# A change to a kernel

A Trainium2 kernel in Tile for eight cores. Each change is traced through the code before it is run; then its result is given, and at the end why.

## The inputs

From the reference program:

~~~python
kernel_name = 'mk_conv_preact_d2_conv_nchw256_49dd4a'
~~~

The reference program's inputs, by name, type and shape, before any split over the cores:

~~~text
x: bfloat16 [8, 256, 56, 56]
L0_conv_weight: bfloat16 [256, 2304]
L1_conv_qkv_w: bfloat16 [768, 256]
L1_conv_proj_w: bfloat16 [256, 512]
L1_conv_bn_gamma: bfloat16 [256]
L1_conv_bn_beta: bfloat16 [256]
L1_conv_bn_mean: bfloat16 [256]
L1_conv_bn_var: bfloat16 [256]
~~~

## The kernel

This version passes the check below. Lines that stand in the diff are not repeated here, as marked.

~~~python
import numpy as np
import ml_dtypes
from concourse import mybir, bass
from concourse.libnrt import PhysicalAddress, logical_to_physical_core_id
import concourse.replica_groups as rg
BF = mybir.dt.bfloat16
F32 = mybir.dt.float32
A = mybir.AluOpType
AF = mybir.ActivationFunctionType
ET = mybir.EngineType
NCORE = 8
TOK = 3136
H = 56
NW = 196
def input_shard_spec():
    return {"x": (("core_a", "core_b", "hbm"), None, None, None)}
def _consts():
    p = np.arange(128)
    win, i, j = p // 16, (p // 4) % 4, p % 4
    same = win[:, None] == win[None, :]
    near = (abs(i[:, None] - i[None, :]) <= 2) & (abs(j[:, None] - j[None, :]) <= 2)
    ident = np.eye(128)
    pool = (same & near) * 0.04
    h4 = (p % 32) // 8
    hm = (h4[:, None] == (np.arange(32) // 8)[None, :]) * 1.0
    h16 = p // 8
    e = np.zeros((128, 2, 32))
    for gg in range(2):
        e[p, gg, gg * 16 + h16] = 1.0
    sel = np.zeros((128, 2, 2, 2, 128))
    for s in range(2):
# ... lines 32 to 42 stand in the diff
    V, S, G, T = nc.vector, nc.scalar, nc.gpsimd, nc.tensor
    PSUM = bass.MemoryType.PSUM
# ... lines 45 to 66 stand in the diff
        Pm = cb[:, 128:256]
# ... lines 68 to 135 stand in the diff
                        for oh in range(2):
# ... lines 137 to 156 stand in the diff
                    pc = ps.tile([128, 448], F32, name="pc", tag="s")
                    n = 0
                    for kh in range(2):
                        for tp in range(9):
                            dy, dx = tp // 3, tp % 3
                            T.matmul(
                                pc[:].rearrange("p (h w) -> p h w", w=H),
                                lhsT=convT[:, kh, tp, oh * 128:(oh + 1) * 128],
                                rhs=xp[:, kh, 8 * k + dy:8 * k + dy + 8, dx + 1:dx + 57],
                                start=n == 0, stop=n == 17,
                            )
                            n += 1
                    dst = x1w[:, oh, k * 448:(k + 1) * 448].rearrange("p (s w i j) -> p s i w j", s=2, w=14, i=4)
                    for s in range(2):
                        V.tensor_tensor(
                            dst[:, s],
                            pc[:, s * 224:(s + 1) * 224].rearrange("p (i w j) -> p i w j", i=4, j=4),
                            xs[:, oh, k * 448 + s * 224:k * 448 + (s + 1) * 224].rearrange("p (i w j) -> p i w j", i=4, j=4),
# ... lines 175 to 353 stand in the diff
~~~

## The check

Each version is built for the chip and then run in the instruction-level simulator with its race detector on. The run must end, and the outputs must be finite and agree with the reference within bounds. A version can fail by a data race, a semaphore race, a deadlock, NaN or inf, wrong values, a read of memory that it has not written, or a refusal by the build. The simulator fills memory that was never written with NaN and refuses most reads of bytes that still belong to an earlier tile. Tile gives a tile its slot at its first write; tiles of one tag take their slots in the order in which the code first writes them, while other ready work may be reordered; a deadlock over slots is found when the kernel is built.

## Change 1, to the kernel above

~~~diff
--- before.py
+++ after.py
@@ -32,11 +32,11 @@
         for gg in range(2):
             for hf in range(2):
                 sel[32 * (2 * s + hf) + 16 * gg + h16, s, gg, hf, p] = 1.0
-    bf = np.concatenate([ident, pool, hm, e.reshape(128, -1), sel.reshape(128, -1)], 1)
+    ind = (win[:, None] == np.arange(8)[None, :]) * 1.0
+    bf = np.concatenate([ident, pool, hm, e.reshape(128, -1), sel.reshape(128, -1), ind], 1)
     gmat = (p[:, None] // 8 == p[None, :] // 8) / 8.0
-    par = np.stack([(win % 2 == 0), (win % 2 == 1)], 1) * 1.0
     eps = np.tile(np.array([1e-5, 1e-15]), (128, 1))
-    f32 = np.concatenate([gmat, par, eps], 1)
+    f32 = np.concatenate([gmat, eps], 1)
     return bf.astype(ml_dtypes.bfloat16), f32.astype(np.float32)
 def kernel(tc, ins, outs):
     nc = tc.nc
@@ -45,22 +45,21 @@
     cb_np, cf_np = _consts()
     cb_d = nc.inline_tensor(cb_np, name="cb")
     cf_d = nc.inline_tensor(cf_np, name="cf")
-    out_v = outs[0].rearrange("b (t p) h w -> b p t (h w)", p=128)
+    out_v = outs[0].rearrange("b (t p) h w -> p b t (h w)", p=128)
     vfix = float(0.04 / np.float32(ml_dtypes.bfloat16(0.04)))
-    chunks = [(512 * k, min(512, TOK - 512 * k)) for k in range(7)]
+    CH = 256
+    chunks = [(t, min(CH, TOK - t)) for t in range(0, TOK, CH)]
+    nch = len(chunks)
     done = [(t + n) // 224 for t, n in chunks]
-    groups = [(0 if k == 0 else done[k - 1], done[k]) for k in range(7)]
-    with (
-        tc.tile_pool(name="const", bufs=1) as cp,
-        tc.tile_pool(name="ps", bufs=4, space=PSUM) as ps,
-        tc.tile_pool(name="ps4", bufs=1, space=PSUM) as ps4,
-    ):
-        rcv = [
-            [cp.tile([128, 2, (b - a) * 224], BF, name=f"rcv{r}_{k}") for k, (a, b) in enumerate(groups)]
-            for r in range(1, NCORE)
-        ]
+    send_at = [1, 3, 5, 7, 9, 11, 12]
+    groups, prev = [], 0
+    for k in send_at:
+        groups.append((prev, done[k]))
+        prev = done[k]
+    with tc.tile_pool(name="const", bufs=1) as cp:
+        rcv = [cp.tile([128, 7, 2, (b - a) * 224], BF, name=f"rcv{k}") for k, (a, b) in enumerate(groups)]
         osb = [cp.tile([128, 2, (b - a) * 224], BF, name=f"osb{k}") for k, (a, b) in enumerate(groups)]
-        shared = [t[:] for row in rcv for t in row]
+        shared = [t[:] for t in rcv]
         cb = cp.tile([128, cb_np.shape[1]], BF, name="cbt")
         cf = cp.tile([128, cf_np.shape[1]], F32, name="cft")
         ident, IP = cb[:, 0:128], cb[:, 0:256]
@@ -68,68 +67,94 @@
         hm = cb[:, 256:288]
         Em = cb[:, 288:352].rearrange("p (g m) -> p g m", g=2)
         Sel = cb[:, 352:1376].rearrange("p (s g h m) -> p s g h m", s=2, g=2, h=2)
-        gmat, par = cf[:, 0:128], cf[:, 128:130]
-        eps_gn, eps_den = cf[:, 130:131], cf[:, 131:132]
-        convT = cp.tile([128, 2, 9, 256], BF, name="convT")
+        ind = cb[:, 1376:1384]
+        gmat = cf[:, 0:128]
+        eps_gn, eps_den = cf[:, 128:129], cf[:, 129:130]
         qkvT = cp.tile([128, 2, 768], BF, name="qkvT")
         projT = cp.tile([128, 4, 256], BF, name="projT")
         bias = cp.tile([128, 2], F32, name="bias")
         x1w = cp.tile([128, 2, TOK], BF, name="x1w")
-        x1n = cp.tile([128, 2, TOK], BF, name="x1n")
-        def group_norm_coeffs(stats, nst, pool, nm):
-            mv = pool.tile([128, 2], F32, name=f"mv{nm}")
-            V.bn_aggr(mv[:], stats)
-            me = pool.tile([128, 2], F32, name=f"me{nm}")
-            V.tensor_copy(me[:, 0:1], mv[:, 0:1])
-            V.scalar_tensor_tensor(me[:, 1:2], mv[:, 0:1], mv[:, 0:1], mv[:, 1:2], op0=A.mult, op1=A.add)
-            pg = ps.tile([128, 512], F32, name="pg", tag="s")
-            T.matmul(pg[:, 0:2], lhsT=gmat, rhs=me[:], start=True, stop=True)
-            gm = pool.tile([128, 2], F32, name=f"gm{nm}")
-            V.tensor_copy(gm[:], pg[:, 0:2])
-            nv = pool.tile([128, 1], F32, name=f"nv{nm}")
-            V.scalar_tensor_tensor(nv[:], gm[:, 0:1], gm[:, 0:1], gm[:, 1:2], op0=A.mult, op1=A.subtract)
-            lv = pool.tile([128, 1], F32, name=f"lv{nm}")
-            S.activation(lv[:], nv[:], AF.Ln, bias=eps_gn, scale=-1.0)
-            rn = pool.tile([128, 2], F32, name=f"rn{nm}")
-            S.activation(rn[:, 0:1], lv[:], AF.Exp, scale=-0.5)
-            V.scalar_tensor_tensor(rn[:, 1:2], gm[:, 0:1], -1.0, rn[:, 0:1], op0=A.mult, op1=A.mult)
-            return rn
-        with tc.tile_pool(name="p1", bufs=1) as p1:
+        vbd = [cp.tile([128, 2, 4, 512], BF, name=f"vbd{i}") for i in range(2)]
+        qbd = [cp.tile([128, 4, 4, CH], BF, name=f"qbd{i}") for i in range(2)]
+        with tc.tile_pool(name="p1", bufs=1) as p1, tc.tile_pool(name="ps", bufs=8, space=PSUM) as ps:
             xs = p1.tile([128, 2, TOK], BF, name="xs")
             xp = p1.tile([128, 2, 58, 60], BF, name="xp")
             wsb = p1.tile([128, 2, 2304], BF, name="wsb")
             qsb = p1.tile([128, 6, 256], BF, name="qsb")
             pw = p1.tile([128, 2, 512], BF, name="pw")
             bn = p1.tile([128, 4, 2], BF, name="bn")
+            convT = p1.tile([128, 2, 9, 256], BF, name="convT")
+            junk = p1.tile([128, 1], F32, name="junk")
             xv = ins["x"][0].rearrange("(t p) h w -> p t (h w)", p=128)
+            wv = ins["L0_conv_weight"].rearrange("(t p) f -> p t f", p=128)
+            HX = 1792
+            nc.sync.dma_start(out=xs[:, 0, 0:HX], in_=xv[:, 0, 0:HX])
             nc.scalar.dma_start(out=cf[:], in_=cf_d[:, :])
-            nc.scalar.dma_start(out=cb[:], in_=cb_d[:, :])
-            wv = ins["L0_conv_weight"].rearrange("(t p) f -> p t f", p=128)
-            for t in range(2):
-                nc.sync.dma_start(out=wsb[:, t], in_=wv[:, t])
-            for t in range(2):
-                nc.sync.dma_start(out=xs[:, t, 0:1792], in_=xv[:, t, 0:1792])
-                nc.sync.dma_start(out=xs[:, t, 1792:], in_=xv[:, t, 1792:])
+            nc.sync.dma_start(out=xs[:, 1, 0:HX], in_=xv[:, 1, 0:HX])
+            nc.scalar.dma_start(out=cb[:, 0:128], in_=cb_d[:, 0:128])
+            nc.sync.dma_start(out=xs[:, 0, HX:], in_=xv[:, 0, HX:])
+            nc.sync.dma_start(out=xs[:, 1, HX:], in_=xv[:, 1, HX:])
+            for kh in range(2):
+                nc.sync.dma_start(out=wsb[:, :, kh * 1152:(kh + 1) * 1152], in_=wv[:, :, kh * 1152:(kh + 1) * 1152])
+            nc.sync.dma_start(out=cb[:, 128:], in_=cb_d[:, 128:])
             qv = ins["L1_conv_qkv_w"].rearrange("(g h t d) c -> t g h d c", g=2, h=16, t=3)
             for t in range(3):
                 for g in range(2):
-                    nc.scalar.dma_start(out=qsb[:, t * 2 + g, :], in_=qv[t, g])
-            nc.scalar.dma_start(out=pw[:], in_=ins["L1_conv_proj_w"].rearrange("(t p) f -> p t f", p=128))
+                    nc.sync.dma_start(out=qsb[:, t * 2 + g, :], in_=qv[t, g])
+            nc.sync.dma_start(out=pw[:], in_=ins["L1_conv_proj_w"].rearrange("(t p) f -> p t f", p=128))
             for q, nm in enumerate(["gamma", "beta", "mean", "var"]):
-                nc.scalar.dma_start(out=bn[:, q, :], in_=ins[f"L1_conv_bn_{nm}"].rearrange("(t p) -> p t", p=128))
+                nc.sync.dma_start(out=bn[:, q, :], in_=ins[f"L1_conv_bn_{nm}"].rearrange("(t p) -> p t", p=128))
             for t in range(2):
                 G.memset(xp[:, t, 0, :], 0.0)
                 G.memset(xp[:, t, 57, :], 0.0)
                 G.memset(xp[:, t, 1:57, 0:2], 0.0)
                 G.memset(xp[:, t, 1:57, 58:60], 0.0)
+            for t in vbd + qbd:
+                G.memset(t[:].rearrange("p a b c -> p (a b c)"), 0.0)
+            def coeffs(me, nm):
+                pg = ps.tile([128, 512], F32, name="pg", tag="s")
+                T.matmul(pg[:, 0:2], lhsT=gmat, rhs=me, start=True, stop=True)
+                gm = cp.tile([128, 2], F32, name=f"gm{nm}")
+                V.tensor_copy(gm[:], pg[:, 0:2])
+                nv = cp.tile([128, 1], F32, name=f"nv{nm}")
+                V.scalar_tensor_tensor(nv[:], gm[:, 0:1], gm[:, 0:1], gm[:, 1:2], op0=A.mult, op1=A.subtract)
+                lv = cp.tile([128, 1], F32, name=f"lv{nm}")
+                S.activation(lv[:], nv[:], AF.Ln, bias=eps_gn, scale=-1.0)
+                rn = cp.tile([128, 2], F32, name=f"rn{nm}")
+                S.activation(rn[:, 0:1], lv[:], AF.Exp, scale=-0.5)
+                V.scalar_tensor_tensor(rn[:, 1:2], gm[:, 0:1], -1.0, rn[:, 0:1], op0=A.mult, op1=A.mult)
+                return rn
+            def aggregate(stats, nm):
+                mv = cp.tile([128, 2], F32, name=f"mv{nm}")
+                V.bn_aggr(mv[:], stats)
+                me = cp.tile([128, 2], F32, name=f"me{nm}")
+                V.tensor_copy(me[:, 0:1], mv[:, 0:1])
+                V.scalar_tensor_tensor(me[:, 1:2], mv[:, 0:1], mv[:, 0:1], mv[:, 1:2], op0=A.mult, op1=A.add)
+                return me
+            S.activation(junk[:], eps_gn, AF.Ln, bias=eps_gn)
+            st1 = p1.tile([128, 2, 7, 6], F32, name="st1")
+            sq = p1.tile([128, 2], F32, name="sq")
+            scr = p1.tile([128, HX], BF, name="scr")
+            S.activation(scr[:], xs[:, 1, 0:HX], AF.Copy, accum_out=sq[:, 0:1])
+            S.activation(scr[:], xs[:, 1, 0:HX], AF.Square, accum_out=sq[:, 1:2])
+            for k in range(7):
+                V.bn_stats(st1[:, 0, k], xs[:, 0, k * 448:(k + 1) * 448])
+            me0 = aggregate(st1[:, 0], "a0")
+            rn1 = [coeffs(me0[:], "a0")]
+            for k in range(4, 7):
+                V.bn_stats(st1[:, 1, k], xs[:, 1, k * 448:(k + 1) * 448])
+            me1 = aggregate(st1[:, 1, 4:7], "a1")
+            V.tensor_scalar(me1[:], me1[:], 3.0 / 7.0, None, op0=A.mult)
+            V.scalar_tensor_tensor(me1[:], sq[:], 1.0 / TOK, me1[:], op0=A.mult, op1=A.add)
+            rn1.append(coeffs(me1[:], "a1"))
             evac = [0]
             def copy_out(dst, src):
                 evac[0] += 1
                 if evac[0] % 2:
+                    S.activation(dst, src, AF.Copy)
+                else:
                     V.tensor_copy(dst, src)
-                else:
-                    S.activation(dst, src, AF.Copy)
-            for kh in range(2):
+            def conv_weights(kh):
                 for tp in range(0, 9, 3):
                     pt = ps.tile([128, 3, 2, 128], BF, name="pt", tag="s")
                     for dt_ in range(3):
@@ -137,20 +162,48 @@
                             wt = wsb[:, oh].rearrange("p (c k) -> p k c", k=9)[:, tp + dt_, kh * 128:(kh + 1) * 128]
                             T.transpose(pt[:, dt_, oh], wt, ident)
                     copy_out(convT[:, kh, tp:tp + 3, :].rearrange("p k o -> p (k o)"), pt[:].rearrange("p k t o -> p (k t o)"))
-            st1 = p1.tile([128, 2, 7, 6], F32, name="st1")
-            rn1 = []
-            for t in range(2):
-                for k in range(7):
-                    V.bn_stats(st1[:, t, k], xs[:, t, k * 448:(k + 1) * 448])
-                rn1.append(group_norm_coeffs(st1[:, t], 7, p1, f"a{t}"))
-            for k in range(7):
+            def normalise(t, r0, r1):
+                dst = xp[:, t, 1 + r0:1 + r1, 2:58]
+                src = xs[:, t, r0 * 56:r1 * 56].rearrange("p (h w) -> p h w", w=H)
+                if t == 0:
+                    V.tensor_scalar(dst, src, rn1[t][:, 0:1], rn1[t][:, 1:2], op0=A.mult, op1=A.add)
+                else:
+                    S.activation(dst, src, AF.Identity, bias=rn1[t][:, 1:2], scale=rn1[t][:, 0:1])
+            normalise(0, 0, 9)
+            conv_weights(0)
+            normalise(1, 0, 9)
+            conv_weights(1)
+            for a in range(9, 56, 8):
                 for t in range(2):
-                    dst = xp[:, t, 1 + 8 * k:9 + 8 * k, 2:58]
-                    src = xs[:, t, k * 448:(k + 1) * 448].rearrange("p (h w) -> p h w", w=H)
-                    if t == 0:
-                        V.tensor_scalar(dst, src, rn1[t][:, 0:1], rn1[t][:, 1:2], op0=A.mult, op1=A.add)
-                    else:
-                        S.activation(dst, src, AF.Identity, bias=rn1[t][:, 1:2], scale=rn1[t][:, 0:1])
+                    normalise(t, a, min(a + 8, 56))
+            def qkv_proj_weights():
+                bnf = p1.tile([128, 4, 2], F32, name="bnf")
+                V.tensor_copy(bnf[:], bn[:])
+                lb = p1.tile([128, 2], F32, name="lb")
+                S.activation(lb[:], bnf[:, 3, :], AF.Ln, bias=eps_gn)
+                inv = p1.tile([128, 2], F32, name="inv")
+                S.activation(inv[:], lb[:], AF.Exp, scale=-0.5)
+                V.tensor_tensor(inv[:], inv[:], bnf[:, 0, :], op=A.mult)
+                mi = p1.tile([128, 2], F32, name="mi")
+                V.tensor_tensor(mi[:], bnf[:, 2, :], inv[:], op=A.mult)
+                V.tensor_tensor(bias[:], bnf[:, 1, :], mi[:], op=A.subtract)
+                pws = p1.tile([128, 2, 4, 4, 32], BF, name="pws")
+                for t in range(2):
+                    V.tensor_scalar(
+                        pws[:, t].rearrange("p c g m -> p g c m"),
+                        pw[:, t].rearrange("p (g c m) -> p g c m", g=4, c=4),
+                        inv[:, t:t + 1], None, op0=A.mult,
+                    )
+                pt = ps.tile([128, 4, 2, 128], BF, name="ptp", tag="s")
+                for c in range(4):
+                    for oh in range(2):
+                        T.transpose(pt[:, c, oh], pws[:, oh, c].rearrange("p g m -> p (g m)"), ident)
+                copy_out(projT[:].rearrange("p c o -> p (c o)"), pt[:].rearrange("p c t o -> p (c t o)"))
+                for kh in range(2):
+                    pt = ps.tile([128, 6, 128], BF, name="ptq", tag="s")
+                    for q in range(6):
+                        T.transpose(pt[:, q], qsb[:, q, kh * 128:(kh + 1) * 128], ident)
+                    copy_out(qkvT[:, kh], pt[:].rearrange("p q o -> p (q o)"))
             st2 = p1.tile([128, 2, 7, 6], F32, name="st2")
             for k in range(7):
                 for oh in range(2):
@@ -175,179 +228,220 @@
                             op=A.add,
                         )
                     V.bn_stats(st2[:, oh, k], x1w[:, oh, k * 448:(k + 1) * 448])
-            bnf = p1.tile([128, 4, 2], F32, name="bnf")
-            V.tensor_copy(bnf[:], bn[:])
-            lb = p1.tile([128, 2], F32, name="lb")
-            S.activation(lb[:], bnf[:, 3, :], AF.Ln, bias=eps_gn)
-            inv = p1.tile([128, 2], F32, name="inv")
-            S.activation(inv[:], lb[:], AF.Exp, scale=-0.5)
-            V.tensor_tensor(inv[:], inv[:], bnf[:, 0, :], op=A.mult)
-            mi = p1.tile([128, 2], F32, name="mi")
-            V.tensor_tensor(mi[:], bnf[:, 2, :], inv[:], op=A.mult)
-            V.tensor_tensor(bias[:], bnf[:, 1, :], mi[:], op=A.subtract)
-            pws = p1.tile([128, 2, 4, 4, 32], BF, name="pws")
-            for t in range(2):
-                V.tensor_scalar(
-                    pws[:, t].rearrange("p c g m -> p g c m"),
-                    pw[:, t].rearrange("p (g c m) -> p g c m", g=4, c=4),
-                    inv[:, t:t + 1], None, op0=A.mult,
-                )
-            pt = ps.tile([128, 4, 2, 128], BF, name="ptp", tag="s")
-            for c in range(4):
-                for oh in range(2):
-                    src = pws[:, oh, c].rearrange("p g m -> p (g m)")
-                    T.transpose(pt[:, c, oh], src, ident)
-            copy_out(projT[:].rearrange("p c o -> p (c o)"), pt[:].rearrange("p c t o -> p (c t o)"))
-            for kh in range(2):
-                pt = ps.tile([128, 6, 128], BF, name="ptq", tag="s")
-                for q in range(6):
-                    T.transpose(pt[:, q], qsb[:, q, kh * 128:(kh + 1) * 128], ident)
-                copy_out(qkvT[:, kh], pt[:].rearrange("p q o -> p (q o)"))
-            rn2 = [group_norm_coeffs(st2[:, t], 7, cp, f"b{t}") for t in range(2)]
-            for a, b in ((0, 512), (512, 1536), (1536, TOK)):
-                for t in range(2):
-                    V.tensor_scalar(x1n[:, t, a:b], x1w[:, t, a:b], rn2[t][:, 0:1], rn2[t][:, 1:2], op0=A.mult, op1=A.add)
-            for t in range(2):
-                V.tensor_scalar(x1w[:, t], x1w[:, t], bias[:, t:t + 1], None, op0=A.add)
+                if k == 2:
+                    qkv_proj_weights()
+            rn2 = [coeffs(aggregate(st2[:, t], f"b{t}")[:], f"b{t}") for t in range(2)]
         with (
             tc.tile_pool(name="p2", bufs=2) as p2,
-            tc.collective(replica_groups=[list(range(NCORE))], shared_outs=shared, sems=7) as cc,
+            tc.tile_pool(name="pbig", bufs=3, space=PSUM) as pb,
+            tc.tile_pool(name="psml", bufs=2, space=PSUM) as ps,
+            tc.collective(replica_groups=[list(range(NCORE))], shared_outs=shared, sems=len(groups)) as cc,
         ):
-            v33 = [p2.tile([128, 2, 8, 33], BF, name=f"v33_{i}", bufs=1) for i in range(3)]
-            for t in v33:
-                G.memset(t[:, :, :, 32:33], 1.0)
-            blk = 0
-            for ck, (c0, cn) in enumerate(chunks):
-                qT = p2.tile([128, 2, 2, 512], BF, name="qT")
-                qz = p2.tile([128, 2, 2, 512], BF, name="qz")
-                qn = p2.tile([128, 2, 2, 512], BF, name="qn")
-                kvs = []
-                for b0 in range(0, cn, 128):
-                    bn_ = min(128, cn - b0)
-                    nw = bn_ // 16
-                    nr = bn_ // 32
-                    t0 = c0 + b0
-                    vv = v33[blk % 3]
-                    blk += 1
-                    pqk = ps.tile([128, 512], F32, name="pqk", tag="s")
-                    pv = ps.tile([128, 512], F32, name="pv", tag="s")
+            def big(nm):
+                return pb.tile([128, 1024], F32, name=nm, tag="b")
+            def small(nm):
+                return ps.tile([128, 512], F32, name=nm, tag="s")
+            st = [dict() for _ in chunks]
+            def blocks(i):
+                return [(b, min(128, chunks[i][1] - 128 * b)) for b in range((chunks[i][1] + 127) // 128)]
+            def norm(i):
+                t0, n = chunks[i]
+                xn = st[i]["xn"] = p2.tile([128, 2, CH], BF, name="xn")
+                for t in range(2):
+                    V.tensor_scalar(xn[:, t, 0:n], x1w[:, t, t0:t0 + n], rn2[t][:, 0:1], rn2[t][:, 1:2], op0=A.mult, op1=A.add)
+                for t in range(2):
+                    V.tensor_scalar(x1w[:, t, t0:t0 + n], x1w[:, t, t0:t0 + n], bias[:, t:t + 1], None, op0=A.add)
+            def qkv(i):
+                xn = st[i]["xn"]
+                raw = st[i]["raw"] = p2.tile([128, 2, 1024], BF, name="raw")
+                for b, m in blocks(i):
+                    pq = big("pqkv")
                     for kh in range(2):
-                        T.matmul(pqk[0:bn_], lhsT=x1n[:, kh, t0:t0 + bn_], rhs=qkvT[:, kh, 0:512], start=kh == 0, stop=kh == 1)
-                        T.matmul(pv[0:bn_, 0:256], lhsT=x1n[:, kh, t0:t0 + bn_], rhs=qkvT[:, kh, 512:768], start=kh == 0, stop=kh == 1)
-                    raw = p2.tile([128, 768], BF, name="raw")
-                    S.activation(raw[0:bn_, 0:512], pqk[0:bn_], AF.Copy)
-                    V.tensor_copy(vv[0:bn_, 0, :, 0:32], pv[0:bn_, 0:256].rearrange("p (g m) -> p g m", m=32))
-                    pp = ps.tile([128, 512], F32, name="pp", tag="s")
-                    T.matmul(pp[0:bn_, 0:256], lhsT=Pm[0:bn_, 0:bn_], rhs=raw[0:bn_, 256:512], start=True, stop=True)
-                    T.matmul(pp[0:bn_, 256:512].rearrange("p (g m) -> p g m", m=32), lhsT=Pm[0:bn_, 0:bn_], rhs=vv[0:bn_, 0, :, 0:32], start=True, stop=True)
-                    S.activation(raw[0:bn_, 512:768], pp[0:bn_, 0:256], AF.Copy)
-                    S.activation(vv[0:bn_, 1, :, 0:32], pp[0:bn_, 256:512].rearrange("p (g m) -> p g m", m=32), AF.Copy, scale=vfix)
-                    pq = ps.tile([128, 2, 2, 128], F32, name="pq", tag="s")
-                    for gg in range(2):
-                        ipv = IP.rearrange("p (s t) -> p s t", s=2)[0:bn_, :, 0:bn_]
-                        T.matmul(pq[:, gg, :, 0:bn_], lhsT=raw[0:bn_, gg * 128:(gg + 1) * 128], rhs=ipv, start=True, stop=True)
-                    S.activation(qT[:, :, :, b0:b0 + bn_].rearrange("p s g t -> p g s t"), pq[:, :, :, 0:bn_], AF.Relu)
-                    km = p2.tile([128, 2, 512], BF, name="km")
-                    for pr in range(2):
-                        V.tensor_scalar(km[0:bn_, pr], raw[0:bn_, 256:768], 0.0, par[0:bn_, pr:pr + 1], op0=A.max, op1=A.mult)
-                    pkv = ps4.tile([128, 4, 512], F32, name="pkv", tag="r4")
-                    for s in range(2):
-                        for gg in range(2):
-                            for pr in range(2):
-                                for r in range(nr):
-                                    for c in range(4):
-                                        o = ((s * 2 + gg) * 2 + pr) * 33
-                                        T.matmul(
-                                            pkv[32 * c:32 * c + 32, r, o:o + 33],
-                                            lhsT=km[32 * r:32 * r + 32, pr, s * 256 + gg * 128 + c * 32:s * 256 + gg * 128 + c * 32 + 32],
-                                            rhs=vv[32 * r:32 * r + 32, s, gg * 4 + c, :],
-                                            start=True, stop=True, tile_position=(32 * r, 32 * c),
-                                        )
-                    kv = p2.tile([128, 4, 8, 32], BF, name="kv", bufs=8)
-                    kvs.append(kv)
-                    pview = pkv[:, 0:nr, 0:264].rearrange("p r (g m) -> p r g m", m=33)
-                    zs = p2.tile([128, 4, 8], F32, name="zs")
-                    V.tensor_copy(
-                        zs[:, :, 0:nw].rearrange("p g (r q) -> p r g q", q=2),
-                        pview[:, :, :, 32].rearrange("p r (g q) -> p r g q", q=2),
-                    )
-                    V.tensor_tensor(
-                        kv[:, 0:nr],
-                        pview[:, :, :, 0:32],
-                        hm.unsqueeze(1).unsqueeze(1).broadcast_to([128, nr, 8, 32]),
-                        op=A.mult,
-                    )
-                    G.tensor_tensor(
-                        qz[:, :, :, b0:b0 + bn_].rearrange("p s g (w t) -> p (s g) w t", t=16),
-                        qT[:, :, :, b0:b0 + bn_].rearrange("p s g (w t) -> p (s g) w t", t=16),
-                        zs[:, :, 0:nw].unsqueeze(3).broadcast_to([128, 4, nw, 16]),
-                        op=A.mult,
-                    )
-                hn = cn // 2
-                pd = ps.tile([128, 512], F32, name="pd", tag="s")
+                        w = xn[:, kh, b * 128:b * 128 + m]
+                        T.matmul(pq[0:m, 0:512], lhsT=w, rhs=qkvT[:, kh, 0:512], start=kh == 0, stop=kh == 1)
+                        T.matmul(pq[0:m, 512:768], lhsT=w, rhs=qkvT[:, kh, 512:768], start=kh == 0, stop=kh == 1)
+                    S.activation(raw[0:m, b, 0:768], pq[0:m, 0:768], AF.Copy)
+            def pooled(i):
+                raw = st[i]["raw"]
+                kr = st[i]["kr"] = p2.tile([128, 2, 512], BF, name="kr", bufs=3)
+                bl = blocks(i)
+                m0, nb = bl[0][1], len(bl)
+                V.tensor_scalar(kr[0:m0, 0:nb, 0:256], raw[0:m0, 0:nb, 256:512], 0.0, None, op0=A.max)
+                for b, m in bl:
+                    pp = small("pp")
+                    T.matmul(pp[0:m, :], lhsT=Pm[0:m, 0:m], rhs=raw[0:m, b, 256:768], start=True, stop=True)
+                    S.activation(raw[0:m, b, 768:1024], pp[0:m, 256:512], AF.Copy, scale=vfix)
+                    S.activation(kr[0:m, b, 256:512], pp[0:m, 0:256], AF.Relu)
+                bd = vbd[i % 2]
+                for w in range(4):
+                    if m0 == 128:
+                        o = bd[:].rearrange("(r w l) b s c -> w s r l b c", r=2, w=4)[w, w]
+                        nc.sync.dma_start(out=o, in_=raw[:, :, 512:1024].rearrange("(r w l) b c -> w r l b c", r=2, w=4)[w])
+                    else:
+                        nc.sync.dma_start(out=bd[16 * w:16 * w + 16, 0, w, :], in_=raw[16 * w:16 * w + 16, 0, 512:1024])
+            def q_transposed(i, b):
+                if b >= len(blocks(i)):
+                    return
+                m = blocks(i)[b][1]
+                if b == 0:
+                    st[i]["qT"] = p2.tile([128, 2, 2, CH], BF, name="qT", bufs=3)
+                pq = small("pq")[:].rearrange("p (g s t) -> p g s t", g=2, s=2)
+                ipv = IP.rearrange("p (s t) -> p s t", s=2)[0:m, :, 0:m]
+                for gg in range(2):
+                    T.matmul(pq[:, gg, :, 0:m], lhsT=st[i]["raw"][0:m, b, gg * 128:(gg + 1) * 128], rhs=ipv, start=True, stop=True)
+                S.activation(st[i]["qT"][:, :, :, b * 128:b * 128 + m].rearrange("p s g t -> p g s t"), pq[:, :, :, 0:m], AF.Relu)
+            def z_and_qz(i):
+                n = chunks[i][1]
+                bl = blocks(i)
+                nw, nb = bl[0][1] // 16, len(bl)
+                pz = small("pz")[:, 0:64].rearrange("p (b g w) -> p b g w", b=2, g=4)
+                for b, m in bl:
+                    for g in range(4):
+                        T.matmul(pz[:, b, g, 0:nw], lhsT=st[i]["kr"][0:m, b, g * 128:(g + 1) * 128], rhs=ind[0:m, 0:nw], start=True, stop=True)
+                zs = p2.tile([128, 4, 2, 8], F32, name="zs")
+                V.tensor_copy(zs[:, :, 0:nb, 0:nw], pz[:, 0:nb, :, 0:nw].rearrange("p b g w -> p g b w"))
+                qz = st[i]["qz"] = p2.tile([128, 4, CH], BF, name="qz")
+                G.tensor_tensor(
+                    qz[:, :, 0:n].rearrange("p g (w t) -> p g w t", t=16),
+                    st[i]["qT"][:, :, :, 0:n].rearrange("p s g (w t) -> p (s g) w t", t=16),
+                    zs[:].rearrange("p g b w -> p g (b w)")[:, :, 0:n // 16].unsqueeze(3).broadcast_to([128, 4, n // 16, 16]),
+                    op=A.mult,
+                )
+            def denominators(i):
+                hn = chunks[i][1] // 2
+                pd = small("pd")
                 for s in range(2):
                     for hf in range(2):
                         j = 2 * s + hf
                         for gg in range(2):
-                            T.matmul(pd[32 * j:32 * j + 32, 0:hn], lhsT=Em[:, gg], rhs=qz[:, s, gg, hf * hn:(hf + 1) * hn], start=gg == 0, stop=gg == 1, tile_position=(0, 32 * j))
-                ld = p2.tile([128, 256], F32, name="ld")
+                            T.matmul(pd[32 * j:32 * j + 32, 0:hn], lhsT=Em[:, gg], rhs=st[i]["qz"][:, 2 * s + gg, hf * hn:(hf + 1) * hn], start=gg == 0, stop=gg == 1, tile_position=(0, 32 * j))
+                ld = p2.tile([128, CH // 2], F32, name="ld")
                 S.activation(ld[:, 0:hn], pd[:, 0:hn], AF.Ln, bias=eps_den)
-                rd = p2.tile([128, 256], BF, name="rd")
+                rd = st[i]["rd"] = p2.tile([128, CH // 2], BF, name="rd")
                 S.activation(rd[:, 0:hn], ld[:, 0:hn], AF.Exp, scale=-1.0)
+            def q_over_den(i):
+                n = chunks[i][1]
+                hn = n // 2
+                pr = big("prd")[:].rearrange("p (s g t) -> p s g t", s=2, g=2)
                 for s in range(2):
                     for gg in range(2):
-                        pr_ = ps.tile([128, 512], F32, name="prd", tag="s")
                         for hf in range(2):
-                            T.matmul(pr_[:, hf * hn:(hf + 1) * hn], lhsT=Sel[:, s, gg, hf], rhs=rd[:, 0:hn], start=True, stop=True)
-                        V.tensor_tensor(qn[:, s, gg, 0:cn], qT[:, s, gg, 0:cn], pr_[:, 0:cn], op=A.mult)
-                pn = ps4.tile([128, 4, 512], F32, name="pn", tag="r4")
-                for w in range(cn // 16):
-                    bi, wr = w // 8, w % 8
-                    for g4 in range(4):
-                        for c in range(4):
-                            T.matmul(
-                                pn[32 * g4:32 * g4 + 32, c, w * 16:w * 16 + 16],
-                                lhsT=kvs[bi][32 * c:32 * c + 32, wr // 2, g4 * 2 + wr % 2, :],
-                                rhs=qn[32 * c:32 * c + 32, g4 // 2, g4 % 2, w * 16:w * 16 + 16],
-                                start=True, stop=True, tile_position=(32 * c, 32 * g4),
-                            )
-                att = p2.tile([128, 4, 512], BF, name="att")
-                S.activation(att[:, :, 0:cn], pn[:, :, 0:cn], AF.Copy)
+                            T.matmul(pr[:, s, gg, hf * hn:(hf + 1) * hn], lhsT=Sel[:, s, gg, hf], rhs=st[i]["rd"][:, 0:hn], start=True, stop=True)
+                qn = p2.tile([128, 4, CH], BF, name="qn")
+                V.tensor_tensor(qn[:, :, 0:n], st[i]["qT"][:, :, :, 0:n].rearrange("p s g t -> p (s g) t"), pr[:, :, :, 0:n].rearrange("p s g t -> p (s g) t"), op=A.mult)
+                for c in range(4):
+                    nc.sync.dma_start(out=qbd[i % 2][32 * c:32 * c + 32, :, c, 0:n], in_=qn[32 * c:32 * c + 32, :, 0:n])
+            def k_t_v(i):
+                kv = st[i]["kv"] = p2.tile([128, 2, 32, 32], BF, name="kv", bufs=2)
+                for b, m in blocks(i):
+                    nr = m // 64
+                    pkv = big("pkv")[:].rearrange("p (r c) -> p r c", r=2)
+                    for g in range(4):
+                        for r in range(nr):
+                            for c in range(4):
+                                o = g * 128 + c * 32
+                                T.matmul(
+                                    pkv[32 * c:32 * c + 32, r, g * 128:(g + 1) * 128].rearrange("p (w m) -> p w m", w=4),
+                                    lhsT=st[i]["kr"][64 * r:64 * r + 64, b, o:o + 32],
+                                    rhs=vbd[i % 2][64 * r:64 * r + 64, b, :, o:o + 32],
+                                    start=True, stop=True, tile_position=(64 * r, 32 * c),
+                                )
+                    V.tensor_tensor(
+                        kv[:, b, 0:16 * nr],
+                        pkv[:, 0:nr].rearrange("p r (a m) -> p (r a) m", m=32),
+                        hm.unsqueeze(1).broadcast_to([128, 16 * nr, 32]),
+                        op=A.mult,
+                    )
+            def q_kv(i):
+                n = chunks[i][1]
+                pn = big("pn")
+                for w in range(n // 16):
+                    b, r, w4 = w // 8, (w // 4) % 2, w % 4
+                    for g in range(4):
+                        T.matmul(
+                            pn[32 * g:32 * g + 32, w * 64:(w + 1) * 64].rearrange("p (c t) -> p c t", c=4),
+                            lhsT=st[i]["kv"][:, b, r * 16 + g * 4 + w4, :],
+                            rhs=qbd[i % 2][:, g, :, w * 16:(w + 1) * 16],
+                            start=True, stop=True, tile_position=(0, 32 * g),
+                        )
+                att = st[i]["att"] = p2.tile([128, 4, CH], BF, name="att")
+                S.activation(
+                    att[:, :, 0:n].rearrange("p c (w t) -> p c w t", t=16),
+                    pn[:, 0:4 * n].rearrange("p (w c t) -> p c w t", c=4, t=16),
+                    AF.Copy,
+                )
+            def project(i):
+                c0, n = chunks[i]
+                py = small("py")[:].rearrange("p (o t) -> p o t", o=2)
                 for oh in range(2):
-                    py = ps.tile([128, 512], F32, name="py", tag="s")
                     for c in range(4):
-                        T.matmul(py[:, 0:cn], lhsT=projT[:, c, oh * 128:(oh + 1) * 128], rhs=att[:, c, 0:cn], start=c == 0, stop=c == 3)
+                        T.matmul(py[:, oh, 0:n], lhsT=projT[:, c, oh * 128:(oh + 1) * 128], rhs=st[i]["att"][:, c, 0:n], start=c == 0, stop=c == 3)
+                for oh in range(2):
                     t = c0
-                    while t < c0 + cn:
-                        st = t // 224
-                        n = min(224 * (st + 1), c0 + cn) - t
-                        gi = next(k for k, (a, b) in enumerate(groups) if a <= st < b)
-                        w0 = (t - 224 * st) // 16
-                        dst = osb[gi][:, oh, (st - groups[gi][0]) * 224:(st - groups[gi][0] + 1) * 224]
-                        dst = dst.rearrange("p (i w j) -> p w i j", i=4, j=4)[:, w0:w0 + n // 16]
+                    while t < c0 + n:
+                        sp = t // 224
+                        m = min(224 * (sp + 1), c0 + n) - t
+                        gi = next(k for k, (a, b) in enumerate(groups) if a <= sp < b)
+                        w0 = (t - 224 * sp) // 16
+                        dst = osb[gi][:, oh, (sp - groups[gi][0]) * 224:(sp - groups[gi][0] + 1) * 224]
                         V.tensor_tensor(
-                            dst,
-                            py[:, t - c0:t - c0 + n].rearrange("p (w i j) -> p w i j", i=4, j=4),
-                            x1w[:, oh, t:t + n].rearrange("p (w i j) -> p w i j", i=4, j=4),
+                            dst.rearrange("p (i w j) -> p w i j", i=4, j=4)[:, w0:w0 + m // 16],
+                            py[:, oh, t - c0:t - c0 + m].rearrange("p (w i j) -> p w i j", i=4, j=4),
+                            x1w[:, oh, t:t + m].rearrange("p (w i j) -> p w i j", i=4, j=4),
                             op=A.add,
                         )
-                        t += n
-                ga, gb = groups[ck]
-                nc.sync.dma_start(out=out_v[0, :, :, ga * 224:gb * 224], in_=osb[ck][:])
+                        t += m
+            def exchange(snd, rec):
                 for arm in tc.SwitchCoreId([ET.Pool, ET.SP], n=128):
                     me = arm.logical % 8
                     base = arm.logical - me
                     pa0 = PhysicalAddress.from_phys(logical_to_physical_core_id(base))
                     if me != 0:
-                        mask = rg.get_dma_mask_from_physical(arm.pa.phys, pa0.phys)
-                        cc.remote_dma(rcv[me - 1][ck][:], osb[ck][:], remote_sem=cc.sems[ck], pid=pa0.pnc, routing_id=pa0.rid, dma_engine_mask=mask)
-                    else:
-                        if ck == 0:
+                        if snd is not None:
+                            mask = rg.get_dma_mask_from_physical(arm.pa.phys, pa0.phys)
+                            cc.remote_dma(rcv[snd][:, me - 1], osb[snd][:], remote_sem=cc.sems[snd], pid=pa0.pnc, routing_id=pa0.rid, dma_engine_mask=mask)
+                        continue
+                    if snd is not None:
+                        a, b = groups[snd]
+                        nc.sync.dma_start(out=out_v[:, 0, :, a * 224:b * 224], in_=osb[snd][:])
+                    if rec is not None:
+                        if rec == 0:
                             cc.wait_entry_barrier(synchronizes=[])
                         inc = sum(
                             bin(rg.get_dma_mask_from_physical(logical_to_physical_core_id(base + r), pa0.phys)).count("1")
                             for r in range(1, 8)
                         )
-                        cc.wait_inc(cc.sems[ck], inc, acquire=[rcv[r][ck][:] for r in range(7)])
-                        for r in range(7):
-                            nc.sync.dma_start(out=out_v[r + 1, :, :, ga * 224:gb * 224], in_=rcv[r][ck][:])
+                        cc.wait_inc(cc.sems[rec], inc, acquire=[rcv[rec][:]])
+                        a, b = groups[rec]
+                        nc.sync.dma_start(
+                            out=out_v[:, 1:8, :, a * 224:b * 224].rearrange("p r t n -> p (r t) n"),
+                            in_=rcv[rec][:].rearrange("p r t n -> p (r t) n"),
+                        )
+            norm(0)
+            for i in range(nch + 3):
+                now, prev, prev2, prev3 = (j if 0 <= j < nch else None for j in (i, i - 1, i - 2, i - 3))
+                if now is not None:
+                    qkv(now)
+                if prev is not None:
+                    denominators(prev)
+                if prev3 is not None:
+                    project(prev3)
+                    if prev3 in send_at:
+                        k = send_at.index(prev3)
+                        exchange(k, k - 1 if k else None)
+                if prev is not None:
+                    k_t_v(prev)
+                if now is not None:
+                    pooled(now)
+                if prev is not None:
+                    q_over_den(prev)
+                if now is not None:
+                    q_transposed(now, 0)
+                if prev2 is not None:
+                    q_kv(prev2)
+                if now is not None:
+                    q_transposed(now, 1)
+                    z_and_qz(now)
+                if i + 1 < nch:
+                    norm(i + 1)
+            exchange(None, len(groups) - 1)
~~~

### Trace

1. Hunks in order.
- `_consts`: `ind` appended to `bf` (columns 1376:1384), `par` dropped from `f32`.
- Setup: chunks of 256 (13, the last of 64), `send_at`, 7 groups, one `rcv` per group.
- Const pool: `ind` added, eps slices moved, `x1n` gone, `vbd` and `qbd` added, `convT` into `p1`, `ps` with 8 banks.
- Loads reordered and split; `coeffs`/`aggregate`; ScalarE sums for half of tile 1.
- `conv_weights`, `normalise`, and `qkv_proj_weights` called at `k == 2`.
- Phase 2: pools `pb` (3 x 2 banks) and `ps` (2 x 1 bank), stage functions, delayed receives.

2. Constants. 128+128+32+64+1024 = 1376, so `cb[:, 1376:1384]` is `ind`. `cf` is 128+2, matching `cf[:, 128:130]`. The two `cb` DMAs cover 0:128 and 128 onward.

3. Groups. `done` at 1,3,5,7,9,11,12 is 2,4,6,9,11,13,14, giving (0,2),(2,4),(4,6),(6,9),(9,11),(11,13),(13,14). After `project(1)`, tokens 0:512 exist and group 0 needs 448. After `project(12)` all 3136 exist. Every `osb` column is written before its send.

4. SBUF bytes per partition.
- Const: `rcv` 87808, `osb` 12544, `cb` 2768, `cf` 520, `qkvT` 3072, `projT` 2048, `x1w` 12544, `vbd` 16384, `qbd` 16384: 154072.
- `p1`: 12544 + 13920 + 9216 + 3072 + 2048 + 9216 + 336 + 336 + 3584 + 2048 = 56320.
- Sum 210392 against about 212,800. Some 32 small tiles at 32 bytes add about 1024, and rounding `cb`, `cf` and the stats about 72: near 211.5 thousand. It fits by about 1.3 KB with 32-byte padding.
- `p2` replaces `p1` with about 46 KB.

5. PSUM: 8 x 1 bank, later 3 x 2 + 2 x 1 = 8. The p1 transposes need at most 2048 bytes per tile.

6. Tile 1 statistics. `sq` holds sum and sum of squares over 1792; `bn_stats` k=4..6 covers 1344 = 3/7 of 3136. `me1*3/7 + sq/TOK` is mean and E[x^2]. `st1[:, 1, 0:4]` is unwritten, but `st1[:, 1, 4:7]` is the only read.

7. Padding and conv. `normalise` covers 0:9, then starts 9,17,...,49, the last ending at 56. Conv k=6 reads padded rows 48 to 57; the memsets write rows 0 and 57 and the side columns. Weight half kh holds columns 1152*kh onward, which `conv_weights(kh)` needs. `qkv_proj_weights` writes `projT`, `qkvT`, `bias` before phase 2.

8. `qkv`: `pq[0:m, 0:512]` fills one bank and `512:768` the next, each its own accumulation group. ScalarE copies 768 columns; reading several banks in one instruction is allowed. `norm(i)` adds `bias` to `x1w` after `xn` is taken, on the same bytes, so Tile keeps the order.

9. `vbd` scatter. `bd[:].rearrange("(r w l) b s c -> w s r l b c", r=2, w=4)[w, w]` is [r=2, l=16, b=2, c=512], and the source splits partitions alike. Does a later dim step partitions? Yes: `l` steps one row. The Trainium skill's DMA page states that the chip takes the partition from dim 0 only, so such a pattern builds and runs but mis-addresses on trn2. Read that way, l=15 lands 120 KiB along the row. Read flat, partition 64r+16w+l of slot w is written, as intended. The exemption for a shape-register destination is not visible here. The page reports the form as built rather than refused; which reading the simulator uses is not printed. This stays open as the main risk.

10. `vbd` contents under the flat reading. Chunk 0 uses buffer 0, chunk 1 buffer 1, chunk 2 buffer 0 after `k_t_v(0)` in iteration 1. Off-diagonal slots stay zero from the memset. Chunk 12 writes partitions 0:64, block 0; `nr = 1` reads only those.

11. `k_t_v`: row tiles 0 and 64 could collide in PSUM. `pkv` puts r=0 and r=1 in different banks, so different row tiles never share one. K=64 operands start at 64r, the output at 32c, matching `tile_position=(64 * r, 32 * c)`. Each matmul is one complete group. `kv` index is r*16+g*4+w.

12. `q_kv`: for w=9, b=1, r=0, w4=1, index 4g+1, the same window. `qbd` has block c nonzero only in slot c, so K=128 yields one result per c. w=7 ends at column 512 and w=8 starts the next bank. The `qbd` DMAs use plain 32-partition slices.

13. z and denominators. `pz` is 2*4*8 = 64 columns; for chunk 12, nb=1, nw=4 and the GpSimd read takes 4 window columns, all written. GpSimd has only SBUF operands. `pd` rows 0:128 are filled by four column tiles; hn=32 at the end. Pooled K lacks `vfix` in numerator and denominator, so the ratio holds.

14. Slots. Tag "s" in one iteration: pd, py, pp, pp, pq, pq, pz; tag "b": pqkv x2, pkv x2, prd, pn. Each is read by work directly after its writes, with inputs from earlier stages. `qT` with 3 buffers written at i is last read at i+1; `kv` at i+2; `att` at i+3. No first write needs a later tile of its tag.

15. Exchange. Seven sems for seven groups, one remote DMA per sender and group; `inc` sums the same masks that the sends use. `exchange(k, k-1)` receives one group late; `exchange(None, 6)` takes the last. Root waits behind `wait_entry_barrier` at rec 0. Senders have no printed wait on root's later work. `(r t)` merges because the batch stride is twice the t stride. Group 0 enters only through `rcv[0]` slots me-1 = 0..6.

16. Weighing. The arithmetic, slots, banks and semaphore counts close. The riskiest new access is the `vbd` scatter of step 9. A chip reading would put rows outside the tile (an out-of-bounds access, G); the flat reading makes it exact, and no printed line shows the check departing from it. The tight SBUF sum is second. A pass is forecast with clear reserve, resting on the diagonal view `[w, w]` filling what `k_t_v` reads.

Verdict before the run: it passes the check (chance of passing: 60 in 100).

### Result

The version read memory that it had not written, or went out of bounds.

~~~text
concourse.bass_interp.WorkerFailure: Worker process crashed during simulation: 1 (exit code 1), 2 (exit code 1), 3 (exit code 1), 4 (exit code 1), 5 (exit code 1), 6 (exit code 1), 7 (exit code 1), 8 (exit code 1)
Worker 1 raised ValueError: raw_678: access pattern [[131072, 2], [1024, 32], [1, 512]] at element offset 512, with 2-byte elements, spans bytes [1024, 65536) of each partition, counted from the tensor's first byte there, but the tensor's bytes there are [0, 4096). On trn2 a run past the end does not wrap into the next partition: it lands on whatever is allocated after the tensor in the same one. Keep the access inside the tensor, or allocate one tensor that covers the whole range
(The other workers' errors are in this exception's `raised`, and on stderr.)
~~~

## Trying a fix

Step 9 names this scatter. The message concerns its source: `raw_678` merges `l` and `b` into `[1024, 32]` behind `r`, so offset 512 reaches byte 65536 of a 4096-byte row. Destination `bd` has the same split; both sides need 16-partition slices with partitions in dim 0.

~~~diff
--- before.py
+++ after.py
@@ -276,6 +276,7 @@
                 for w in range(4):
                     if m0 == 128:
-                        o = bd[:].rearrange("(r w l) b s c -> w s r l b c", r=2, w=4)[w, w]
-                        nc.sync.dma_start(out=o, in_=raw[:, :, 512:1024].rearrange("(r w l) b c -> w r l b c", r=2, w=4)[w])
+                        for r in range(2):
+                            q0 = 64 * r + 16 * w
+                            nc.sync.dma_start(out=bd[q0:q0 + 16, :, w, :], in_=raw[q0:q0 + 16, :, 512:1024])
                     else:
                         nc.sync.dma_start(out=bd[16 * w:16 * w + 16, 0, w, :], in_=raw[16 * w:16 * w + 16, 0, 512:1024])
~~~

Each of eight DMAs now covers partitions `64r+16w` onward on both sides, with only `b` and the column as later dims, the form the `wsb` loads already use. The bytes moved equal the intended diagonal, and no memory is added. The remaining risk lies behind the crash: the mixed 64-row by 32-column tiles, the delayed receives and the block-diagonal numerics have not been shown to run to the end. A pass is likelier than not. Chance of passing: 77 in 100.

The patched version passed the check.

The run confirms that plain 16-partition slices on both sides cure the fault, and that the stages behind it run to the end within bounds; the patched version was not run on a chip. The destination's part of the repair was not tested alone, since the message names the source only. Nothing of the change is given up: a full chunk's four scatters become eight that move the same bytes, and the 64-row chunk keeps its branch.

## Why change 1 failed

The Trainium skill's DMA page has the deciding rule: a DMA's partitions come from dim 0 alone, and a later step, even of a whole row, runs on along the same partition. The page measured such DMAs on trn2 landing in unrelated SBUF bytes, so a chip would be harmed too.

Before the change these lines had no such DMA. V was copied by engines into `vv[0:bn_, 0, :, 0:32]` and `vv[0:bn_, 1, :, 0:32]`, with partitions in dim 0, and matmuls read it in plain partition slices, `vv[0:bn_, 0, :, 0:32]` for the pooling and 32 partitions at a time for the product with `km`.

The trace in hindsight. Step 9 found the line and the rule, then left it open: "which reading the simulator uses is not printed". Step 10 carried on "under the flat reading", and step 16 forecast a pass on it. The skill page's report that the form builds was treated as if it left room for a pass, although the check also fails a version for wrong values or for a read of memory that it has not written. Step 9 was right that nothing printed brings in the shape-register exemption: the code has a plain `dma_start` between two tiles. That left the rule in force, so the point was not open.

Step 9 also worked only the destination (15 * 8192 bytes = 120 KiB, correct). It passed over the source with "the source splits partitions alike" and did not compute its span, although the same rule puts that outside the tile as well.

The tight SBUF total of step 4 is unchanged by the repair, and the patched version passed.

To carry over. When a DMA view of an SBUF tile splits the partition axis by `rearrange`, check that only dim 0 still steps partitions, on source and destination alike. If a later dim steps whole rows, compute its span against the tile's bytes per partition and count it as a fault.
